# A change to a kernel

A Trainium2 kernel in raw Bass. Each change is traced through the code before it is run; then its result is given, and at the end why.

## The inputs

The reference program's inputs, by name, type and shape:

~~~text
L0_attn_x: float32 [4, 512, 128]
L0_attn_Wq: float32 [128, 144]
L0_attn_bq: float32 [144]
L0_attn_Wk: float32 [128, 128]
L0_attn_bk: float32 [128]
L0_attn_Wv: float32 [128, 128]
L0_attn_bv: float32 [128]
L0_attn_Wo: float32 [128, 128]
L0_attn_bo: float32 [128]
L0_attn_qn_w: float32 [8]
L0_attn_kn_w: float32 [8]
L0_ffn_Wr: float32 [128, 16]
L0_ffn_Wg: float32 [16, 128, 64]
L0_ffn_Wu: float32 [16, 128, 64]
L0_ffn_Wd: float32 [16, 64, 128]
L0_ffn_Sg: float32 [128, 128]
L0_ffn_Su: float32 [128, 128]
L0_ffn_Sd: float32 [128, 128]
L1_attn_Wq: float32 [128, 128]
L1_attn_Wk: float32 [128, 128]
L1_attn_Wv: float32 [128, 128]
L1_ffn_Wg: float32 [8, 128]
L1_ffn_W1: float32 [8, 352, 128]
L1_ffn_W2: float32 [8, 128, 352]
L1_ffn_W3: float32 [8, 352, 128]
~~~

## The kernel

This version passes the check below. Parts that the changes do not touch are left out, as marked.

~~~python
import concourse.bass as bass
from concourse import mybir
from contextlib import ExitStack
import struct
F32 = mybir.dt.float32
BF16 = mybir.dt.bfloat16
I32 = mybir.dt.int32
ACT = mybir.ActivationFunctionType
ALU = mybir.AluOpType
AXIS = mybir.AxisListType
B, N, D = 4, 512, 128
H, HD = 16, 8
P = 128
J = N // P
T = B * J
G, HG = 4, 4
VROW = H * (HD + 1) + 24
STACK = 9 * HD
MAXROWS = 3
SLOTS = 7
BANK = 512
HIDS = 5
PROBS = 3
LN_EPS = 1e-5
RMS_EPS = 1e-6
SCALE = float(HD) ** -0.5
TWO_ONES = struct.unpack("<f", b"\x80\x3f\x80\x3f")[0]
NOT_THERE = -1.0
TAKEN = -2.0
E = (16, 8)
Q = (12, 10)
NB = (48, 40)
CHUNKS = (1, 3)
ROWS = ((P,), (P, P, 96))
WROW = (256, 2 * 352 + 3 * P)
WBUF = (24, 6)
VGW = (160, 136)
def seq(A):
    return A % B
def schedule():
    at = []
    def put(time, *found):
        at.append((time, len(at), found))
    for A in range(2 * B):
        l, s = A // B, A % B
        put(4 * A + 0.3, "HAND", A)
        for g in range(G):
            t = 4 * A + g
            put(t - 1.75, "RF", A, g)
            for u in range(HG * J):
                put(t - 0.7 + u / 16, "M", A, g, u)
            put(t + 0.48, "NT", A, g)
            for j in range(J):
                for a in range(HG):
                    put(t + 0.95 + (HG * j + a) / 16, "E", A, g, j, a)
                put(t + 0.95 + 0.25 * (j + 1) + 0.15, "PV", A, g, j)
            put(t + 2.2, "PO", A, g)
            put(t + 2.35, "AT", A, g)
# ... lines 59 to 76 left out
            put(t + 0.5, "BO", A)
            put(t + 0.6, "SG", A)
            put(t + 0.6, "SU", A)
            put(t + 0.6, "GA", "SG", A)
            put(t + 1.1, "SD", A)
        else:
            put(t + 0.3, "VG", A, 0)
            put(t + 0.3, "VG", A, 1)
            for a in range(2):
                put(t + 0.35, "QK", A, a)
        for a in range(2):
            put(t + (0.85, 0.4)[l] + 0.05 * a, "HI", A, a)
            put(t + (0.9, 0.45)[l] + 0.05 * a, "PT", A, a)
        put(t + (1.2, 0.75)[l], "PW", A)
    for l in range(2):
        t = (2.95, 18.3)[l]
        put((0.0, 0.05)[l], "ZERO", l)
        put(t, "RT", l)
        put(t + 0.15, "RW", l)
        put(t + 0.5, "RK", l)
        put(t + 0.55, "SL", l)
        for k in range(T):
            put(t + 0.8 + 0.12 * k, "SC", l, k)
        step = (0.45, 0.6)[l]
        down = (0.5, 0.65)[l]
        for q in range(Q[l]):
            t = (6.2, 21.5)[l] + step * q
            for b in range(4 * q, 4 * q + 4):
                last_use = t + step * ((b - WBUF[l]) // 4 - q) + down
                put(max(t - 0.9, last_use + 0.02) if b >= WBUF[l] else t - 1.5, "WL", l, b)
            put(t - 0.6, "XL", l, q)
            put(t, "XG", l, q)
            if l == 0:
                put(t + 0.15, "GU", q)
                put(t + 0.15, "GA", "GU", q)
            else:
# ... lines 113 to 119 left out
        for k in range(T):
            put(t + 0.12 * k, "YG", l, k)
        for s in range(B):
            put(t + 0.48 * (s + 1) + 0.25, "YC", l, s)
    for s in range(B):
        put(30.7 + 0.01 * s if s < B - 1 else 99, "OUT", s)
    return [found for _, _, found in sorted(at)]
FILLS = {"XT", "QV", "QK", "VG", "SG", "SU", "SD", "RK", "XG", "GU", "GG", "UU", "DN",
         "M", "NT", "E", "AT", "OT", "OY"}
class Plan:
    def __init__(self):
        self.order = schedule()
        self.index = {stage: k for k, stage in enumerate(self.order)}
        self.ring, self.nth = {}, {}
        uses = [0] * SLOTS
        for stage in self.order:
            if stage[0] in FILLS:
                s = len(self.ring) % SLOTS
                self.ring[stage], self.nth[stage] = s, uses[s]
                uses[s] += 1
        self.gated = {stage[1:]: k for k, stage in enumerate(x for x in self.order if x[0] == "GA")}
    def before(self, a, b):
        return self.index[a] < self.index[b]
    def down_of(self, n):
        found = [a for a, k in self.gated.items() if k == n][0]
        return {"SG": ("SD", *found[1:]), "GU": ("DN", 0, *found[1:]), "GG": ("DN", 1, *found[1:2])}[found[0]]
def both_layers(nc, hbm):
    plan = Plan()
    with ExitStack() as ctx:
        def sb(name, shape, dt=F32):
            return ctx.enter_context(nc.sbuf_tensor(name, shape, dt))
        def sem(name):
            return ctx.enter_context(nc.semaphore(name))
# ... lines 153 to 179 left out
        rest = sb("rest", [P, 2, N])
# ... lines 181 to 185 left out
        q_stack = sb("q_stack", [STACK + MAXROWS, H, N], BF16)
# ... lines 187 to 192 left out
        mxT = sb("mxT", [3 * HG, 2, N], BF16)
# ... lines 194 to 214 left out
        place = sb("place", [P, T, E[0]])
        place_sum = sb("place_sum", [P, T])
        place_ab = sb("place_ab", [P, 2, T])
        index = [sb(f"index{l}", [P, 2, T], I32) for l in range(2)]
# ... lines 219 to 229 left out
        up = sb("up", [P, 2, N])
# ... lines 231 to 234 left out
        slot = [ctx.enter_context(nc.psum_tensor(f"slot{k}", [P, BANK], F32)) for k in range(SLOTS)]
        pv_ps = ctx.enter_context(nc.psum_tensor("pv_ps", [P, BANK], F32))
        full = [sem(f"full{k}") for k in range(SLOTS)]
        free = [sem(f"free{k}") for k in range(SLOTS)]
# ... lines 239 to 242 left out
        consts_set = sem("consts_set")
# ... lines 244 to 255 left out
        hi_done = sem("hi_done")
        parts_done = sem("parts_done")
        parts_out = [sem(f"{a}_parts_out") for a in "qk"]
        stack_in = [sem(f"stack_in{g}") for g in range(G)]
        v_done = sem("v_done")
        mxp_done = sem("mxp_done")
        mx_out = sem("mx_out")
        mx_in = [sem(f"mx_in{g}") for g in range(G)]
        p_used = sem("p_used")
        pv_out = sem("pv_out")
        xa_done = sem("xa_done")
        logits_done = sem("logits_done")
        exp_done = sem("exp_done")
# ... lines 269 to 283 left out
        def filled(stage):
            return full[plan.ring[stage]], plan.nth[stage] + 1
        def emptied(stage):
            return free[plan.ring[stage]], plan.nth[stage] + 1
        def free_of(stage):
            return free[plan.ring[stage]]
        def vacant(eng, stage):
            if plan.nth[stage]:
                eng.wait_ge(free[plan.ring[stage]], plan.nth[stage])
        def tiles(A):
            return slice(J * seq(A), J * seq(A) + J)
        def v_of(A, j, h):
            c0 = h * (HD + 1)
            return v[:, A % 2, j, c0:c0 + 32]
        block = ctx.enter_context(nc.Block())
        @block.sync
        def _(sp):
# ... lines 301 to 311 left out
            sp.dma_start(steps[:], hbm["steps"].partition_broadcast(P)).then_inc(loaded, 16)
            sp.dma_start(blocks[:], hbm["blocks"].partition_broadcast(P)).then_inc(loaded, 16)
            for l in range(2):
                sp.dma_start(tri[l][:].rearrange("p a b -> p (a b)"), hbm[f"tri{l}"].partition_broadcast(P))\
                  .then_inc(loaded, 16)
            sp.dma_start(w_att1[:], hbm["w_att1"]).then_inc(loaded, 16)
            for stage in plan.order:
                kind = stage[0]
                if kind == "ZERO":
                    l = stage[1]
                    if l == 0:
                        sp.wait_ge(consts_set, 3)
                    sp.dma_start(hbm[f"xs{l}"].rearrange("(b p) d -> p b d", p=P),
                                 zeros[:].unsqueeze(1).broadcast_to([P, NB[l], D])).then_inc(zeroed[l], 16)
                elif kind == "PW":
                    A = stage[1]
                    for a in range(2):
                        sp.wait_ge(parts_done, 2 * A + a + 1)
                        sp.dma_start(hbm["parts"][A, a].rearrange("k p t -> p k t"), parts[:, a])\
                          .then_inc(parts_out[a], 16)
                elif kind == "RF":
                    A, g = stage[1:]
                    if A == 0 and g == 0:
                        sp.wait_ge(consts_set, 4)
                    if A >= 1:
                        sp.wait_ge(p_used, ((A - 1) * G + g + 1) * J)
                    heads = slice(g * HG, (g + 1) * HG)
                    q_rows = hbm["parts"][A, 0].rearrange("k (d h) t -> (k d) h t", h=H)[:, heads, :]
                    sp.wait_ge(parts_out[0], 16 * (A + 1))
                    for b in range(3):
# ... lines 342 to 346 left out
                        sp.dma_start(k_stack[b * 3 * HD:(b + 1) * 3 * HD, heads, :],
                                     k_rows.unsqueeze(0).broadcast_to([3, HD, HG, N]))\
                          .then_inc(stack_in[g], 16)
                elif kind == "NT":
                    A, g = stage[1:]
                    sp.wait_ge(*emptied(stage))
                    sp.dma_start(hbm["maxima"][A, g], mxT[:, g % 2, :]).then_inc(mx_out, 16)
                    sp.wait_ge(mx_out, 16 * (A * G + g + 1))
                    sp.dma_start(q_stack[STACK:STACK + MAXROWS, g * HG:(g + 1) * HG, :],
                                 hbm["maxima"][A, g].rearrange("(a h) t -> a h t", h=HG)).then_inc(mx_in[g], 16)
                elif kind == "WL":
                    l, b = stage[1:]
                    if b == 0:
                        sp.wait_ge(expert_done, l + 1)
                        if l == 1:
                            sp.wait_ge(*filled(("DN", 0, Q[0] - 1)))
                    if b >= WBUF[l]:
                        sp.wait_ge(*filled(("DN", l, (b - WBUF[l]) // 4)))
                    e = sp.value_load(expert[l][0:1, b:b + 1], min_val=0, max_val=E[l] - 1)
                    sp.dma_start(wbuf[l][:, b % WBUF[l], :],
# ... lines 367 to 380 left out
                elif kind == "YS":
                    l, q = stage[1:]
                    sp.wait_ge(*emptied(("DN", l, q)))
                    sp.dma_start(hbm[f"ys{l}"][4 * q * P:4 * (q + 1) * P, :].rearrange("(b p) d -> p b d", p=P),
                                 ys[:, q % 2]).then_inc(ys_out[l][q % 2], 16)
# ... lines 386 to 390 left out
                      .then_inc(out_done, 16)
            sp.wait_ge(out_done, 16 * B)
        @block.tensor
        def _(pe):
            pe.wait_ge(first_in, 64)
            pe.wait_ge(consts_set, 4)
            for stage in plan.order:
                kind = stage[0]
                if stage in plan.ring:
                    ps = slot[plan.ring[stage]]
                    slot_full = full[plan.ring[stage]]
                    vacant(pe, stage)
                if kind == "XT":
                    A = stage[1]
# ... lines 405 to 408 left out
                elif kind == "QV":
                    A, j = stage[1:]
                    pe.wait_ge(*emptied(("XT", A)))
                    nc.tensor.matmul(ps[:, 0:2 * D + VGW[0]], xnT[:, A % 2, j * P:(j + 1) * P], w_tok[:],
                                     start=True, stop=True).then_inc(slot_full, 1)
                elif kind == "VG":
                    A, half = stage[1:]
# ... lines 416 to 435 left out
                elif kind in ("SG", "SU"):
                    A = stage[1]
# ... lines 438 to 440 left out
                    nc.tensor.matmul(ps[:, 0:N], w_shared[:, ("SG", "SU").index(kind), :], xnT[:, A % 2, :],
                                     start=True, stop=True).then_inc(slot_full, 1)
                elif kind == "SD":
                    A = stage[1]
# ... lines 445 to 502 left out
                elif kind == "M":
# ... lines 504 to 507 left out
                    nc.tensor.matmul(ps[:, 0:N], q_stack[0:STACK, h, j * P:(j + 1) * P], k_stack[0:STACK, h, :],
                                     start=True, stop=True).then_inc(slot_full, 1)
                elif kind == "NT":
                    A, g = stage[1:]
# ... lines 512 to 516 left out
                        last = nc.tensor.transpose(psb[0:3 * HG, j * P:(j + 1) * P],
                                                   mx_parts[:, g, j].rearrange("p a h -> p (a h)"), ident_b[:])
                    last.then_inc(slot_full, 1)
                elif kind == "E":
                    A, g, j, a = stage[1:]
                    if j == 0 and a == 0:
                        pe.wait_ge(mx_in[g], 16 * (A + 1))
                    h = g * HG + a
                    nc.tensor.matmul(ps[:, 0:N], k_stack[0:STACK + MAXROWS, h, j * P:(j + 1) * P], q_stack[:, h, :],
                                     start=True, stop=True).then_inc(slot_full, 1)
                elif kind == "PV":
                    A, g, j = stage[1:]
                    k = (A * G + g) * J + j
# ... lines 530 to 546 left out
                elif kind == "OT":
                    A = stage[1]
                    pe.wait_ge(*emptied(("AT", A, G - 1)))
                    for j in range(J):
                        last = nc.tensor.transpose(ps[:, j * P:(j + 1) * P], att[:, j, :], ident[:])
                    last.then_inc(slot_full, 1)
                elif kind == "OY":
                    A = stage[1]
                    pe.wait_ge(*emptied(("OT", A)))
                    for j in range(J):
                        last = nc.tensor.matmul(ps[:, j * D:(j + 1) * D], attT[:, j * P:(j + 1) * P], w_out[:],
                                                start=True, stop=True)
                    last.then_inc(slot_full, 1)
        @block.scalar
        def _(sc):
            sc.wait_ge(first_in, 64)
            for stage in plan.order:
                kind = stage[0]
                if stage in plan.ring:
                    ps = slot[plan.ring[stage]]
                    slot_free = free[plan.ring[stage]]
                if kind == "XT":
                    A = stage[1]
                    sc.wait_ge(*filled(stage))
                    nc.scalar.activation(xnT[:, A % 2, :], ps[:, 0:N], ACT.Copy).then_inc(slot_free, 1)
                elif kind == "QK":
                    A, a = stage[1:]
                    sc.wait_ge(*filled(stage))
                    if A >= 1:
                        sc.wait_ge(parts_done, 2 * (A - 1) + a + 1)
                    if A < B:
                        nc.scalar.activation(qk[:, a, :], ps[:, 0:N], ACT.Copy, scale=norm_w[:, a:a + 1])\
# ... lines 579 to 587 left out
                elif kind == "SS":
                    A = stage[1]
# ... lines 590 to 594 left out
                elif kind == "GS":
                    A = stage[1]
# ... lines 597 to 627 left out
                elif kind == "XG":
                    l, q = stage[1:]
                    sc.wait_ge(*filled(stage))
                    nc.scalar.activation(xgT[:, q % 2, :], ps[:, 0:N], ACT.Copy).then_inc(slot_free, 1)
                elif kind == "DN":
                    l, q = stage[1:]
                    sc.wait_ge(*filled(stage))
                    if q >= 2:
                        sc.wait_ge(ys_out[l][q % 2], 16 * (q // 2))
                    elif l == 1:
                        sc.wait_ge(ys_out[0][q % 2], 16 * (Q[0] // 2))
                    nc.scalar.activation(ys[:, q % 2].rearrange("p b d -> p (b d)"), ps[:, 0:N], ACT.Copy)\
                        .then_inc(slot_free, 1)
                elif kind == "NT":
                    A, g = stage[1:]
                    k = A * G + g
                    sc.wait_ge(*filled(stage))
                    if k >= 2:
                        sc.wait_ge(mx_out, 16 * (k - 1))
                    nc.scalar.activation(mxT[:, g % 2, :], ps[:].bitcast(BF16)[0:3 * HG, 0:N], ACT.Copy)\
                        .then_inc(slot_free, 1)
                elif kind == "E":
                    A, g, j, a = stage[1:]
                    sc.wait_ge(*filled(stage))
                    k = (A * G + g) * J + j
                    if a == 0 and k >= PROBS:
                        sc.wait_ge(p_used, k + 1 - PROBS)
                    nc.scalar.activation(probsT[:, k % PROBS, a, :], ps[:, 0:N], ACT.Exp, scale=SCALE).then_inc(slot_free, 1)
                elif kind == "PO":
                    A, g = stage[1:]
                    sc.wait_ge(p_used, (A * G + g + 1) * J)
                    nc.scalar.activation(pv_sb[:, g % 2, :], pv_ps[:], ACT.Copy).then_inc(pv_out, 1)
                elif kind == "OT":
                    sc.wait_ge(*filled(stage))
                    nc.scalar.activation(attT[:], ps[:, 0:N], ACT.Copy).then_inc(slot_free, 1)
        @block.vector
        def _(ve):
            used = [0]
            def link(ins):
                used[0] += 1
                ins.then_inc(dve_chain, 1)
                ve.wait_ge(dve_chain, used[0])
            nc.vector.memset(minus_half[:], -0.5).then_inc(consts_set, 1)
            nc.vector.memset(v[:], 1.0).then_inc(consts_set, 1)
            nc.vector.memset(zeros[:], 0.0).then_inc(consts_set, 1)
            nc.vector.memset(top2[:], NOT_THERE)
            nc.vector.memset(ones_b[:], 1.0)
            for l in range(2):
                nc.vector.memset(mask[l][:, T, :], 0.0)
                nc.vector.memset(probs[l][:], NOT_THERE)
            link(nc.vector.memset(hid[64:P], 0.0))
            ve.wait_ge(first_in, 64)
            nc.vector.tensor_copy(ident_b[:], ident[:]).then_inc(casts_set, 1)
            ve.wait_ge(x_in, 16)
            for stage in plan.order:
                kind = stage[0]
                if stage in plan.ring:
                    ps = slot[plan.ring[stage]]
                    slot_free = free[plan.ring[stage]]
                if kind == "LN":
                    A = stage[1]
                    if A == 1:
                        ve.wait_ge(x_rest_in, 16)
                    if A >= B:
                        ve.wait_ge(*emptied(("OY", A - B)))
                        ve.wait_ge(yc_done, A - B + 1)
                    for j in range(J):
# ... lines 695 to 700 left out
                elif kind == "XN":
                    A = stage[1]
# ... lines 703 to 722 left out
                elif kind == "SS":
                    A = stage[1]
# ... lines 725 to 727 left out
                elif kind == "NM":
                    A = stage[1]
# ... lines 730 to 734 left out
                elif kind == "GS":
                    A = stage[1]
# ... lines 737 to 748 left out
                elif kind == "SD":
                    A = stage[1]
# ... lines 751 to 754 left out
                elif kind == "OY":
                    A = stage[1]
# ... lines 757 to 762 left out
                elif kind == "XA":
                    A = stage[1]
# ... lines 765 to 768 left out
                elif kind == "YC":
                    l, s = stage[1:]
                    A = l * B + s
# ... lines 772 to 789 left out
                elif kind == "HAND":
                    A = stage[1]
# ... lines 792 to 847 left out
                    nc.vector.tensor_copy(rank[:, :, 0:e], slot[plan.ring["RK", l]][:, 0:(T + 1) * e]
                                          .rearrange("p (t e) -> p t e", e=e)).then_inc(free_of(("RK", l)), 1)
# ... lines 850 to 899 left out
        def _(gp):
            used = [0]
            def link(ins):
                used[0] += 1
                ins.then_inc(pool_chain, 1)
                gp.wait_ge(pool_chain, used[0])
            nc.gpsimd.memset(k_stack[64:96].rearrange("p h t -> p (h t)").bitcast(F32), TWO_ONES).then_inc(consts_set, 1)
            gp.wait_ge(consts_set, 4)
            for stage in plan.order:
                kind = stage[0]
                if kind == "LN":
                    A = stage[1]
                    gp.wait_ge(var_done, A + 1)
                    nc.gpsimd.tensor_tensor(rstd[:], var_eps[:], minus_half[:].broadcast_to([P, J]), ALU.pow)\
                        .then_inc(rstd_done, 1)
                elif kind == "BO":
                    A = stage[1]
                    gp.wait_ge(xn_done, A + 1)
                    if A == 0:
                        gp.wait_ge(loaded, 144)
                    nc.gpsimd.tensor_tensor(x[:, tiles(A), :], x[:, tiles(A), :],
                                            bias_out[:].unsqueeze(1).broadcast_to([P, J, D]), ALU.add).then_inc(bo_done, 1)
                elif kind == "SQ":
                    A = stage[1]
                    for j in range(J):
                        gp.wait_ge(*emptied(("QV", A, j)))
                    nc.gpsimd.tensor_tensor(squares[:].rearrange("p a t -> p (a t)"), qk_tok, qk_tok, ALU.mult)\
                        .then_inc(sq_done, 1)
                elif kind == "PT":
                    A, a = stage[1:]
                    gp.wait_ge(hi_done, 2 * A + a + 1)
                    link(nc.gpsimd.tensor_tensor(rest[:, a], qk[:, a], parts[:, a, 0], ALU.subtract))
                    link(nc.gpsimd.tensor_tensor(parts[:, a, 1], qk[:, a], parts[:, a, 0], ALU.subtract))
                    nc.gpsimd.tensor_tensor(parts[:, a, 2], rest[:, a], parts[:, a, 1], ALU.subtract)\
                        .then_inc(parts_done, 1)
                elif kind == "SC":
                    l, k = stage[1:]
                    if k == 0:
                        gp.wait_ge(zeroed[l], 16)
                        gp.wait_ge(index_done, l + 1)
                    for ab in range(2):
                        gp.indirect_dma_start(hbm[f"xs{l}"], bass.IndirectOffsetOnAxis(ap=index[l][:, ab, k:k + 1], axis=0),
                                              xn[:, k, :], None).then_inc(scattered[l], 16)
                elif kind == "YG":
                    l, k = stage[1:]
# ... lines 945 to 948 left out
                    if j == 0 and l * B + s >= 1:
                        gp.wait_ge(yc_done, l * B + s)
                    for ab in range(2):
                        gp.indirect_dma_start(yg[:, ab, j, :], None, hbm[f"ys{l}"],
                                              bass.IndirectOffsetOnAxis(ap=index[l][:, ab, k:k + 1], axis=0))\
                          .then_inc(yg_in[l], 16)
                elif kind == "GA":
                    source = stage[1:]
                    n = plan.gated[source]
                    rows = {"SG": P, "GU": 64, "GG": ROWS[1][source[2]] if source[0] == "GG" else 0}[source[0]]
                    gp.wait_ge(*emptied(source))
                    if source[0] != "GU":
                        gp.wait_ge(*emptied(({"SG": "SU", "GG": "UU"}[source[0]], *source[1:])))
                    if n >= HIDS:
                        gp.wait_ge(*filled(plan.down_of(n - HIDS)))
                    nc.gpsimd.tensor_tensor(hid[0:rows, n % HIDS, :], th[0:rows, n % 2, :], up[0:rows, n % 2, :], ALU.mult)\
                        .then_inc(h_done, 1)
                elif kind == "M" and stage[3] == HG * J - 1:
                    A, g = stage[1:3]
                    for u in range(HG * J):
                        gp.wait_ge(*emptied(("M", A, g, u)))
                    hi, mid, lo = (mx_parts[:, g, :, a, :] for a in range(3))
                    link(nc.gpsimd.tensor_scalar(mx_neg[:], mx[:, g].rearrange("p h j -> p j h"), -1.0, None, ALU.mult))
                    link(nc.gpsimd.tensor_copy(hi, mx_neg[:]))
                    link(nc.gpsimd.tensor_tensor(mx_rest[:], mx_neg[:], hi, ALU.subtract))
                    link(nc.gpsimd.tensor_copy(mid, mx_rest[:]))
                    nc.gpsimd.tensor_tensor(lo, mx_rest[:], mid, ALU.subtract).then_inc(mxp_done, 1)
def kernel(**inputs):
# ... lines 977 to 1013 left out
    given, hbm = {}, {}
    for name, z in arrays.items():
        z = np.ascontiguousarray(z)
        given[f"in_{name}"] = z
        hbm[name] = nc.dram_tensor(f"in_{name}", z.shape, mybir.dt.from_np(z.dtype), kind="ExternalInput").ap()
    hbm["parts"] = nc.dram_tensor("parts_hbm", (2 * B, 2, 3, P, N), BF16, kind="Internal").ap()
    hbm["maxima"] = nc.dram_tensor("maxima_hbm", (2 * B, G, 3 * HG, N), BF16, kind="Internal").ap()
    for l in range(2):
        hbm[f"xs{l}"] = nc.dram_tensor(f"xs{l}_hbm", (NB[l] * P, D), F32, kind="Internal").ap()
        hbm[f"ys{l}"] = nc.dram_tensor(f"ys{l}_hbm", (NB[l] * P, D), F32, kind="Internal").ap()
    hbm["out"] = nc.dram_tensor("out", (B, N, D), F32, kind="ExternalOutput").ap()
    both_layers(nc, hbm)
    r = run_bass_kernel_spmd(nc, [given], core_ids=[0])
    return r.results[0]["out"]
~~~

## The check

Each version is built for the chip and then run in the instruction-level simulator with its race detector on. The run must end, and the outputs must be finite and agree with the reference within bounds. A version can fail by a data race, a semaphore race, a deadlock, NaN or inf, wrong values, a read of memory that it has not written, or a refusal by the build. The simulator fills memory that was never written with NaN and refuses most reads of bytes that still belong to an earlier tile. The race detector takes semaphore waits and drains, with what follows from them, as order. Queue order serves between TensorE's matmuls and transposes, except in the row-tile case below; on another engine it does not order a compute instruction's write after an earlier compute instruction's read, whatever the distance. It also counts as data races, when nothing orders them, two engines on one PSUM bank and 32-partition quadrant, reads included; two matmuls from different row tiles of one tiling mode into one bank and quadrant; and two Pool instructions in which different Q7 cores both read or both write the same 16 partitions, the cores being counted from each operand's start partition. A wait on an engine's compute instruction covers its earlier compute instructions. Most reads of SBUF or PSUM bytes last written under another tensor's name are refused, padding included.

## Change 1, to the kernel above

~~~diff
--- before.py
+++ after.py
@@ -37,10 +37,10 @@
 VGW = (160, 136)
 def seq(A):
     return A % B
-def schedule():
-    at = []
-    def put(time, *found):
-        at.append((time, len(at), found))
+def moments():
+    at = {}
+    def put(time, *stage):
+        at[stage] = time
     for A in range(2 * B):
         l, s = A // B, A % B
         put(4 * A + 0.3, "HAND", A)
@@ -49,6 +49,7 @@
             put(t - 1.75, "RF", A, g)
             for u in range(HG * J):
                 put(t - 0.7 + u / 16, "M", A, g, u)
+            put(t + 0.3, "MP", A, g)
             put(t + 0.48, "NT", A, g)
             for j in range(J):
                 for a in range(HG):
@@ -80,8 +81,8 @@
             put(t + 0.6, "GA", "SG", A)
             put(t + 1.1, "SD", A)
         else:
-            put(t + 0.3, "VG", A, 0)
-            put(t + 0.3, "VG", A, 1)
+            for half in range(2):
+                put(t + 0.3, "VG", A, half)
             for a in range(2):
                 put(t + 0.35, "QK", A, a)
         for a in range(2):
@@ -97,13 +98,11 @@
         put(t + 0.55, "SL", l)
         for k in range(T):
             put(t + 0.8 + 0.12 * k, "SC", l, k)
-        step = (0.45, 0.6)[l]
-        down = (0.5, 0.65)[l]
+        step, down = ((0.45, 0.5), (0.6, 0.65))[l]
         for q in range(Q[l]):
             t = (6.2, 21.5)[l] + step * q
             for b in range(4 * q, 4 * q + 4):
-                last_use = t + step * ((b - WBUF[l]) // 4 - q) + down
-                put(max(t - 0.9, last_use + 0.02) if b >= WBUF[l] else t - 1.5, "WL", l, b)
+                put(t - 1.5, "WL", l, b)
             put(t - 0.6, "XL", l, q)
             put(t, "XG", l, q)
             if l == 0:
@@ -123,26 +122,261 @@
             put(t + 0.48 * (s + 1) + 0.25, "YC", l, s)
     for s in range(B):
         put(30.7 + 0.01 * s if s < B - 1 else 99, "OUT", s)
-    return [found for _, _, found in sorted(at)]
-FILLS = {"XT", "QV", "QK", "VG", "SG", "SU", "SD", "RK", "XG", "GU", "GG", "UU", "DN",
-         "M", "NT", "E", "AT", "OT", "OY"}
+    return at
+class Task:
+    def __init__(self, engine, stage, wanted, holds, lasts, needs):
+        self.engine, self.stage, self.wanted = engine, stage, wanted
+        self.holds, self.lasts, self.needs = holds, lasts, needs
+        self.end = None
+FREED_BY = {"XT": "ACT", "QV": "DVE", "VG": "DVE", "QK": "ACT", "SG": "DVE", "SU": "ACT", "SD": "DVE", "RK": "DVE",
+            "XG": "ACT", "GU": "DVE", "GG": "DVE", "UU": "ACT", "DN": "ACT", "M": "DVE", "NT": "ACT", "E": "ACT",
+            "AT": "DVE", "OT": "ACT", "OY": "DVE"}
+AT_ONCE = {"M": 3, "E": 3}
+def freer(stage):
+    kind = stage[0]
+    if kind in ("SG", "GU", "GG"):
+        return "DVE", ("GA", *stage)
+    if kind == "RK":
+        return "DVE", ("SL", stage[1])
+    return FREED_BY[kind], stage
+def gated_order(at):
+    found = sorted((time, stage[1:]) for stage, time in at.items() if stage[0] == "GA")
+    return [stage for _, stage in found]
+def tasks():
+    at = moments()
+    gated = gated_order(at)
+    place = {stage: n for n, stage in enumerate(gated)}
+    found = {}
+    latest = {}
+    def add(engine, stage, holds, lasts, *needs, chain=None):
+        needs = [need for need in needs if need]
+        if chain:
+            if (engine, chain) in latest:
+                needs.append(latest[engine, chain])
+            latest[engine, chain] = (engine, stage)
+        found[engine, stage] = Task(engine, stage, at[stage], holds, lasts, needs)
+    def down_of(n):
+        kind, *rest = gated[n]
+        return {"SG": ("SD", *rest), "GU": ("DN", 0, *rest), "GG": ("DN", 1, *rest[:1])}[kind]
+    pe, act, dve, pool, sp = "PE", "ACT", "DVE", "POOL", "SP"
+    for A in range(2 * B):
+        l, s = A // B, A % B
+        new = A >= 1
+        x_ready = [(dve, ("OY", A - B)), (dve, ("YC", 0, s))] if l else []
+        add(dve, ("LN", A), 1.75, 1.8, *x_ready, new and (dve, ("XN", A - 1)))
+        add(pool, ("LN", A), 1.05, 1.1, (dve, ("LN", A)))
+        add(dve, ("XN", A), 1.1, 1.25, (pool, ("LN", A)), A == B and (pool, ("SC", 0, T - 1)), chain="XN")
+        users = []
+        if A >= 2:
+            if A - 2 < B:
+                users = [(pe, ("QV", A - 2, j)) for j in range(J)] + [(pe, ("SG", A - 2)), (pe, ("SU", A - 2))]
+            else:
+                users = [(pe, ("VG", A - 2, k)) for k in range(2)] + [(pe, ("QK", A - 2, k)) for k in range(2)]
+        add(pe, ("XT", A), 0.43, 0.7, (dve, ("XN", A)), *users, chain="XT")
+        add(act, ("XT", A), 0.5, 0.66, (pe, ("XT", A)))
+        if l == 0:
+            for j in range(J):
+                before = [(pe, ("QK", A - 1, a)) for a in range(2)] + [(dve, ("SS", A - 1))] if new and j == 0 else []
+                add(pe, ("QV", A, j), 0.7, 0.9, (act, ("XT", A)), *before, chain="QV")
+                add(dve, ("QV", A, j), 0.6, 0.7, (pe, ("QV", A, j)), chain="QV")
+            add(pool, ("SQ", A), 2.1, 2.2, (dve, ("QV", A, J - 1)), new and (pool, ("PT", A - 1, 1)))
+            add(dve, ("SS", A), 1.15, 1.25, (pool, ("SQ", A)), new and (dve, ("NM", A - 1)))
+            add(act, ("SS", A), 3.0, 3.1, (dve, ("SS", A)), new and (dve, ("NM", A - 1)))
+            add(dve, ("NM", A), 2.2, 2.3, (act, ("SS", A)))
+            for a in range(2):
+                add(pe, ("QK", A, a), 0.43, 0.7, (dve, ("NM", A)), chain="QK")
+            add(act, ("GS", A), 0.25, 0.3, (dve, ("QV", A, J - 1)), chain="GS")
+            add(dve, ("GS", A), 0.2, 0.3, (act, ("GS", A)))
+            add(pool, ("BO", A), 1.25, 1.3, (dve, ("XN", A)), chain="BO")
+            add(dve, ("SD", A), 0.65, 0.75, (pe, ("SD", A)), (pool, ("BO", A)))
+        else:
+            for half in range(2):
+                add(pe, ("VG", A, half), 0.47, 0.7, (act, ("XT", A)), chain="VG")
+                add(dve, ("VG", A, half), 0.4, 0.5, (pe, ("VG", A, half)), chain="VG")
+            for a in range(2):
+                add(pe, ("QK", A, a), 0.86, 1.1, (act, ("XT", A)), chain="QK")
+        for a in range(2):
+            add(act, ("QK", A, a), 0.5, 0.66, (pe, ("QK", A, a)), new and (pool, ("PT", A - 1, a)), chain="QK")
+            add(act, ("HI", A, a), 0.53, 0.68, (act, ("QK", A, a)), new and (sp, ("PW", A - 1)), chain="HI")
+            add(pool, ("PT", A, a), 3.6, 3.7, (act, ("HI", A, a)), chain="PT")
+        add(sp, ("PW", A), 0.9, 4.0, (pool, ("PT", A, 0)), (pool, ("PT", A, 1)), chain="PW")
+        values = [(dve, ("QV", A, J - 1))] if l == 0 else [(dve, ("VG", A, half)) for half in range(2)]
+        add(dve, ("HAND", A), 0.45, 0.55, *values, A >= 2 and (pe, ("PV", A - 2, G - 1, J - 1)), chain="HAND")
+        for g in range(G):
+            k = A * G + g
+            add(sp, ("RF", A, g), 3.4, 5.6, (sp, ("PW", A)), new and (pe, ("PV", A - 1, g, J - 1)), chain="RF")
+            for u in range(HG * J):
+                add(pe, ("M", A, g, u), 0.216, 0.45, u == 0 and (sp, ("RF", A, g)), chain="M")
+                add(dve, ("M", A, g, u), 0.62, 0.75, (pe, ("M", A, g, u)), chain="M")
+            add(pool, ("MP", A, g), 1.7, 1.75, (dve, ("M", A, g, HG * J - 1)), chain="MP")
+            add(pe, ("NT", A, g), 0.25, 0.5, (pool, ("MP", A, g)), chain="NT")
+            k2 = ((k - 2) // G, (k - 2) % G)
+            add(act, ("NT", A, g), 0.5, 0.65, (pe, ("NT", A, g)), k >= 2 and (sp, ("NT", *k2)), chain="NT")
+            add(sp, ("NT", A, g), 0.75, 3.2, (act, ("NT", A, g)), chain="NT")
+            for j in range(J):
+                n = k * J + j
+                for a in range(HG):
+                    add(pe, ("E", A, g, j, a), 0.216, 0.45, (sp, ("NT", A, g)), chain="E")
+                    old = n - PROBS
+                    used = (pe, ("PV", old // (G * J), old // J % G, old % J)) if old >= 0 else None
+                    add(act, ("E", A, g, j, a), 0.51, 0.66, (pe, ("E", A, g, j, a)), used, chain="E")
+                add(pe, ("PV", A, g, j), 1.07, 1.3, *[(act, ("E", A, g, j, a)) for a in range(HG)], (dve, ("HAND", A)),
+                    j == 0 and k >= 1 and (act, ("PO", (k - 1) // G, (k - 1) % G)),
+                    j == 0 and k >= 2 and (pe, ("AT", *k2)), chain="PV")
+            add(act, ("PO", A, g), 0.5, 0.66, (pe, ("PV", A, g, J - 1)), chain="PO")
+            add(pe, ("AT", A, g), 0.43, 0.7, (act, ("PO", A, g)), chain="AT")
+            free_att = []
+            if g == 0 and new:
+                free_att = [(pe, ("OT", A - 1)) if A - 1 < B else (dve, ("XA", A - 1))]
+            add(dve, ("AT", A, g), 0.75, 0.85, (pe, ("AT", A, g)), l == 0 and (dve, ("GS", A)), *free_att, chain="AT")
+        if l == 0:
+            add(pe, ("OT", A), 0.43, 0.7, (dve, ("AT", A, G - 1)), new and (pe, ("OY", A - 1)))
+            add(act, ("OT", A), 0.5, 0.66, (pe, ("OT", A)))
+            add(pe, ("OY", A), 0.92, 1.15, (act, ("OT", A)))
+            add(dve, ("OY", A), 0.65, 0.75, (pe, ("OY", A)), (dve, ("SD", A)))
+        else:
+            add(dve, ("XA", A), 0.65, 0.75, (dve, ("AT", A, G - 1)))
+            add(sp, ("OUT", s), 0.4, 4.0, (dve, ("XA", A)), (dve, ("YC", 1, s)))
+    for l in range(2):
+        e = E[l]
+        add(sp, ("ZERO", l), 0.4, 16.0)
+        logits = [(dve, ("QV", A, J - 1)) for A in range(B)] if l == 0 else \
+            [(dve, ("VG", A, half)) for A in range(B, 2 * B) for half in range(2)]
+        add(dve, ("RT", l), 0.9, 1.0, *logits)
+        add(act, ("RT", l), 0.4, 0.5, (dve, ("RT", l)))
+        add(dve, ("RW", l), 6.5, 6.6, (act, ("RT", l)))
+        add(pe, ("RK", l), 1.3, 1.6, (dve, ("RW", l)))
+        add(dve, ("SL", l), 7.0, 7.1, (pe, ("RK", l)))
+        for k in range(T):
+            add(pool, ("SC", l, k), 1.96, 4.0, (dve, ("SL", l)), (sp, ("ZERO", l)), chain="SC")
+        for b in range(NB[l]):
+            over = b - WBUF[l]
+            add(sp, ("WL", l, b), 1.15, (3.3, 6.0)[l], (dve, ("SL", l)), over >= 0 and (pe, ("DN", l, over // 4)),
+                l == 1 and b == 0 and (pe, ("DN", 0, Q[0] - 1)), chain="WL")
+        for q in range(Q[l]):
+            old = (pe, ("XG", l, q - 2)) if q >= 2 else (pe, ("XG", 0, Q[0] - 2 + q)) if l else (pe, ("QK", B - 1, 1))
+            add(sp, ("XL", l, q), 0.4, 3.5, (pool, ("SC", l, T - 1)), old, chain="XL")
+            users = [] if q < 2 else [(pe, ("GU", q - 2))] if l == 0 else \
+                [(pe, (kind, q - 2, c)) for kind in ("GG", "UU") for c in range(3)]
+            if l == 1 and q < 2:
+                users = [(pe, ("GU", Q[0] - 2 + q))]
+            add(pe, ("XG", l, q), 0.43, 0.7, (sp, ("XL", l, q)), *users, chain="XG")
+            add(act, ("XG", l, q), 0.5, 0.66, (pe, ("XG", l, q)), chain="XG")
+            add(pe, ("DN", l, q), (0.92, 2.8)[l], (1.2, 3.1)[l],
+                *[(pool, ("GA", *stage)) for stage in gated
+                  if stage == ("GU", q) and l == 0 or stage[:2] == ("GG", q) and l == 1], chain="DN")
+            stored = (sp, ("YS", l, q - 2)) if q >= 2 else (sp, ("YS", 0, Q[0] - 2 + q)) if l else None
+            add(act, ("DN", l, q), 0.5, 0.66, (pe, ("DN", l, q)), stored, chain="DN")
+            add(sp, ("YS", l, q), 0.42, 3.3, (act, ("DN", l, q)), chain="YS")
+        for k in range(T):
+            s = k // J
+            before = (dve, ("YC", l, s - 1)) if s else (dve, ("YC", 0, B - 1)) if l else None
+            add(pool, ("YG", l, k), 1.92, 4.0, *[(sp, ("YS", l, q)) for q in range(Q[l])], before, chain="YG")
+        for s in range(B):
+            add(dve, ("YC", l, s), 2.1, 2.2, (pool, ("YG", l, J * s + J - 1)), l == 0 and (dve, ("SD", s)), chain="YC")
+    for n, stage in enumerate(gated):
+        kind, *rest = stage
+        free = [(pool, ("GA", *gated[n - 2]))] if n >= 2 else []
+        older = (pe, down_of(n - HIDS)) if n >= HIDS else None
+        if kind == "SG":
+            up = ("SU", *rest)
+            source = (act, ("XT", rest[0]))
+            for part in (stage, up):
+                add(pe, part, 0.86, 1.1, source, chain="gated")
+        elif kind == "GU":
+            up = None
+            q = rest[0]
+            add(pe, stage, 0.92, 1.2, (act, ("XG", 0, q)), (sp, ("WL", 0, 4 * q + 3)), chain="gated")
+        else:
+            q, c = rest
+            up = ("UU", *rest)
+            for part in (stage, up):
+                add(pe, part, 0.92, 1.2, (act, ("XG", 1, q)), (sp, ("WL", 1, 4 * q + 3)), chain="gated")
+        add(act, stage, 0.5 if up else 1.0, 0.66 if up else 1.2, (pe, stage), *free, chain="gated")
+        if up:
+            add(act, up, 0.5, 0.66, (pe, up), *free, chain="gated")
+        add(dve, ("GA", *stage), 0.62, 0.75, (act, stage), (pe, stage), chain="gated")
+        add(pool, ("GA", *stage), 1.3, 1.35, (dve, ("GA", *stage)), up and (act, up), older, chain="gated")
+        if kind == "SG":
+            add(pe, ("SD", *rest), 0.92, 1.2, (pool, ("GA", *stage)))
+    return found, gated
+def engine_orders():
+    found, gated = tasks()
+    waiting = {key: set(task.needs) for key, task in found.items()}
+    after = {key: [] for key in found}
+    for key, task in found.items():
+        for need in waiting[key]:
+            after[need].append(key)
+    ready = {engine: [] for engine in ("PE", "ACT", "DVE", "POOL", "SP")}
+    number = {key: k for k, key in enumerate(found)}
+    for key, left in waiting.items():
+        if not left:
+            ready[key[0]].append(key)
+    frees = {freer(stage): stage for engine, stage in found if engine == "PE" and stage[0] in FILLS}
+    busy = {engine: 0.0 for engine in ready}
+    ends = []
+    orders = {engine: [] for engine in ready}
+    ring, open_slots, held = {}, list(range(SLOTS)), {}
+    now = 0.0
+    while True:
+        moved = True
+        while moved:
+            moved = False
+            for engine in ready:
+                if busy[engine] > now:
+                    continue
+                could = ready[engine]
+                if engine == "PE":
+                    could = [key for key in could if key[1][0] not in FILLS or
+                             open_slots and held.get(key[1][0], 0) < AT_ONCE.get(key[1][0], SLOTS)]
+                if not could:
+                    continue
+                key = min(could, key=lambda k: (found[k].wanted, number[k]))
+                ready[engine].remove(key)
+                task = found[key]
+                busy[engine] = now + task.holds
+                ends.append((now + task.lasts, key))
+                orders[engine].append(key[1])
+                if engine == "PE" and key[1][0] in FILLS:
+                    ring[key[1]] = open_slots.pop(0)
+                    held[key[1][0]] = held.get(key[1][0], 0) + 1
+                moved = True
+        if not ends:
+            break
+        later = [time for time in busy.values() if time > now] + [time for time, _ in ends]
+        now = min(time for time in later if time > now) if any(time > now for time in later) else now
+        done = [entry for entry in ends if entry[0] <= now]
+        ends = [entry for entry in ends if entry[0] > now]
+        for _, key in sorted(done):
+            found[key].end = now
+            if key in frees:
+                stage = frees[key]
+                open_slots.append(ring[stage])
+                held[stage[0]] -= 1
+            for other in after[key]:
+                waiting[other].discard(key)
+                if not waiting[other]:
+                    ready[other[0]].append(other)
+    left = [key for key, task in found.items() if task.end is None]
+    assert not left, left[:10]
+    return orders, ring, gated, now
+FILLS = set(FREED_BY)
 class Plan:
     def __init__(self):
-        self.order = schedule()
-        self.index = {stage: k for k, stage in enumerate(self.order)}
-        self.ring, self.nth = {}, {}
+        self.orders, self.ring, gated, self.span = engine_orders()
+        self.gated_stages = gated
+        self.gated = {stage: n for n, stage in enumerate(gated)}
+        self.nth = {}
         uses = [0] * SLOTS
-        for stage in self.order:
-            if stage[0] in FILLS:
-                s = len(self.ring) % SLOTS
-                self.ring[stage], self.nth[stage] = s, uses[s]
-                uses[s] += 1
-        self.gated = {stage[1:]: k for k, stage in enumerate(x for x in self.order if x[0] == "GA")}
+        for stage in self.orders["PE"]:
+            if stage in self.ring:
+                self.nth[stage] = uses[self.ring[stage]]
+                uses[self.ring[stage]] += 1
     def before(self, a, b):
-        return self.index[a] < self.index[b]
+        return self.orders["DVE"].index(a) < self.orders["DVE"].index(b)
     def down_of(self, n):
-        found = [a for a, k in self.gated.items() if k == n][0]
-        return {"SG": ("SD", *found[1:]), "GU": ("DN", 0, *found[1:]), "GG": ("DN", 1, *found[1:2])}[found[0]]
+        kind, *rest = self.gated_stages[n]
+        return {"SG": ("SD", *rest), "GU": ("DN", 0, *rest), "GG": ("DN", 1, *rest[:1])}[kind]
 def both_layers(nc, hbm):
     plan = Plan()
     with ExitStack() as ctx:
@@ -259,7 +493,6 @@
         stack_in = [sem(f"stack_in{g}") for g in range(G)]
         v_done = sem("v_done")
         mxp_done = sem("mxp_done")
-        mx_out = sem("mx_out")
         mx_in = [sem(f"mx_in{g}") for g in range(G)]
         p_used = sem("p_used")
         pv_out = sem("pv_out")
@@ -315,7 +548,7 @@
                 sp.dma_start(tri[l][:].rearrange("p a b -> p (a b)"), hbm[f"tri{l}"].partition_broadcast(P))\
                   .then_inc(loaded, 16)
             sp.dma_start(w_att1[:], hbm["w_att1"]).then_inc(loaded, 16)
-            for stage in plan.order:
+            for stage in plan.orders["SP"]:
                 kind = stage[0]
                 if kind == "ZERO":
                     l = stage[1]
@@ -350,10 +583,9 @@
                 elif kind == "NT":
                     A, g = stage[1:]
                     sp.wait_ge(*emptied(stage))
-                    sp.dma_start(hbm["maxima"][A, g], mxT[:, g % 2, :]).then_inc(mx_out, 16)
-                    sp.wait_ge(mx_out, 16 * (A * G + g + 1))
-                    sp.dma_start(q_stack[STACK:STACK + MAXROWS, g * HG:(g + 1) * HG, :],
-                                 hbm["maxima"][A, g].rearrange("(a h) t -> a h t", h=HG)).then_inc(mx_in[g], 16)
+                    for a in range(MAXROWS):
+                        sp.dma_start(q_stack[STACK + a:STACK + a + 1, g * HG:(g + 1) * HG, :],
+                                     mxT[a * HG:(a + 1) * HG, g % 2, :]).then_inc(mx_in[g], 16)
                 elif kind == "WL":
                     l, b = stage[1:]
                     if b == 0:
@@ -394,7 +626,7 @@
         def _(pe):
             pe.wait_ge(first_in, 64)
             pe.wait_ge(consts_set, 4)
-            for stage in plan.order:
+            for stage in plan.orders["PE"]:
                 kind = stage[0]
                 if stage in plan.ring:
                     ps = slot[plan.ring[stage]]
@@ -520,7 +752,7 @@
                 elif kind == "E":
                     A, g, j, a = stage[1:]
                     if j == 0 and a == 0:
-                        pe.wait_ge(mx_in[g], 16 * (A + 1))
+                        pe.wait_ge(mx_in[g], 16 * MAXROWS * (A + 1))
                     h = g * HG + a
                     nc.tensor.matmul(ps[:, 0:N], k_stack[0:STACK + MAXROWS, h, j * P:(j + 1) * P], q_stack[:, h, :],
                                      start=True, stop=True).then_inc(slot_full, 1)
@@ -560,7 +792,7 @@
         @block.scalar
         def _(sc):
             sc.wait_ge(first_in, 64)
-            for stage in plan.order:
+            for stage in plan.orders["ACT"]:
                 kind = stage[0]
                 if stage in plan.ring:
                     ps = slot[plan.ring[stage]]
@@ -643,7 +875,7 @@
                     k = A * G + g
                     sc.wait_ge(*filled(stage))
                     if k >= 2:
-                        sc.wait_ge(mx_out, 16 * (k - 1))
+                        sc.wait_ge(mx_in[(k - 2) % G], 16 * MAXROWS * ((k - 2) // G + 1))
                     nc.scalar.activation(mxT[:, g % 2, :], ps[:].bitcast(BF16)[0:3 * HG, 0:N], ACT.Copy)\
                         .then_inc(slot_free, 1)
                 elif kind == "E":
@@ -679,7 +911,7 @@
             ve.wait_ge(first_in, 64)
             nc.vector.tensor_copy(ident_b[:], ident[:]).then_inc(casts_set, 1)
             ve.wait_ge(x_in, 16)
-            for stage in plan.order:
+            for stage in plan.orders["DVE"]:
                 kind = stage[0]
                 if stage in plan.ring:
                     ps = slot[plan.ring[stage]]
@@ -905,7 +1137,7 @@
                 gp.wait_ge(pool_chain, used[0])
             nc.gpsimd.memset(k_stack[64:96].rearrange("p h t -> p (h t)").bitcast(F32), TWO_ONES).then_inc(consts_set, 1)
             gp.wait_ge(consts_set, 4)
-            for stage in plan.order:
+            for stage in plan.orders["POOL"]:
                 kind = stage[0]
                 if kind == "LN":
                     A = stage[1]
@@ -963,8 +1195,8 @@
                         gp.wait_ge(*filled(plan.down_of(n - HIDS)))
                     nc.gpsimd.tensor_tensor(hid[0:rows, n % HIDS, :], th[0:rows, n % 2, :], up[0:rows, n % 2, :], ALU.mult)\
                         .then_inc(h_done, 1)
-                elif kind == "M" and stage[3] == HG * J - 1:
-                    A, g = stage[1:3]
+                elif kind == "MP":
+                    A, g = stage[1:]
                     for u in range(HG * J):
                         gp.wait_ge(*emptied(("M", A, g, u)))
                     hi, mid, lo = (mx_parts[:, g, :, a, :] for a in range(3))
@@ -1017,7 +1249,6 @@
         given[f"in_{name}"] = z
         hbm[name] = nc.dram_tensor(f"in_{name}", z.shape, mybir.dt.from_np(z.dtype), kind="ExternalInput").ap()
     hbm["parts"] = nc.dram_tensor("parts_hbm", (2 * B, 2, 3, P, N), BF16, kind="Internal").ap()
-    hbm["maxima"] = nc.dram_tensor("maxima_hbm", (2 * B, G, 3 * HG, N), BF16, kind="Internal").ap()
     for l in range(2):
         hbm[f"xs{l}"] = nc.dram_tensor(f"xs{l}_hbm", (NB[l] * P, D), F32, kind="Internal").ap()
         hbm[f"ys{l}"] = nc.dram_tensor(f"ys{l}_hbm", (NB[l] * P, D), F32, kind="Internal").ap()
~~~

### Trace

1. Hunks in order.
- `schedule()` becomes `moments()`, a dict from stage to time. It gains a stage `"MP"`, and the `WL` times become `t - 1.5`.
- `Task`, `FREED_BY`, `AT_ONCE`, `tasks()` and `engine_orders()` are new: a small list scheduler giving each engine its own stage order and each PSUM fill a slot.
- `Plan` takes `orders`, `ring` and `gated` from it and counts `nth` over the PE order. `before` looks only in the DVE order.
- Semaphore `mx_out` and DRAM `maxima` are removed. SP `NT` makes three SBUF-to-SBUF DMAs from `mxT` to `q_stack`, each adding 16 to `mx_in[g]`.
- PE `E` waits `16 * MAXROWS * (A + 1)`, and ACT `NT` waits on `mx_in` of k-2.
- The five engine loops walk their own orders, and Pool's maxima split hangs on `"MP"`.

2. Are the new DMA operands legal? The destination is `q_stack[72+a:73+a, 4g:4g+4, :]`, 1x4x512. The source is `mxT[4a:4a+4, g%2, :]`, 4x512. Both have 2048 bf16 elements and both step partitions in dim 0 only. Ranks differ, but `k_stack[b * 3 * HD:...]` (24x4x512) already takes a 3x8x4x512 source, so ranks need not agree. No cast is made, so SP may issue it. Rows of `mxT` follow `"p a h -> p (a h)"`, row 4a+h; source partition h goes to head 4g+h of row 72+a. Row a=2, h=3 is partition 11, the last of 12. The old `"(a h) t -> a h t"` gave the same placement.

3. Do the `mx_in` counts agree? Each (A,g) adds 48. For A=0, E waits 48; A=3, 192; A=7, 384. Could DMAs of A+1 fill in for those of A? SP `NT` (1,0) waits for ACT `NT` (1,0), k=4. ACT at k=2 waited `mx_in[0]` >= 48, so all three DMAs of (0,0) had landed. In general k+4 comes after k+2 on ACT, as `chain="NT"` keeps. No partial counts mix.

4. Is `mxT[:, g%2]` overwritten while the DMA reads it? ACT k=2 waits `mx_in[0]` >= 48*(0//4+1)=48; k=5 waits `mx_in[3]` >= 48; k=31 waits `mx_in[1]` (k-2=29, A=7) >= 384. That is exactly the DMA group of the same parity. The removed `mx_out` waits covered the HBM round trip and this reuse; the round trip is gone and the reuse is closed by this line.

5. Are rows 72 to 74 of `q_stack` overwritten while the E matmuls of A-1 read them? SP `RF` (A,g) waits `p_used >= ((A-1)*G+g+1)*J`; for (1,0) that is 4. PV (0,0,3) is behind every E of (0,0) in PE completion order. SP `NT` (A,g) follows because it needs M, which needs RF. The rows of `k_stack` opposite them are set by the Pool memset, awaited in SP's first `RF`, which the chain keeps first. `ZERO` 0 (0.0) precedes `ZERO` 1 (0.05), both ready at time 0, so the `consts_set` wait still leads.

6. Can the separate orders deadlock? Every order comes from one simulated run in which a task starts only after its needs end. A wait outside the model is what could close a cycle. Printed waits against needs:
- SP `PW`: both `PT`, present. `RF`: PV of A-1, present. `WL`: `SL`, DN((b-WBUF)//4), and DN(0,11) at l=1 b=0, all present.
- WL (1,6..9) needs DN (1,0), while GG of q=1 needs WL (1,7): forward only.
- ACT `DN`: `YS` (q-2), or YS (0,10)/(0,11) for layer 1, where 16*(12//2)=96 equals six stores per parity. `E`: PV n-3. `PO`: PV j=3. All present.
- Pool `SQ`, `PT`, `BO`, `GA`, `MP`, `YG`: present. GA's `older` is `down_of(n - HIDS)`; three GG chunks per q put n-5 at an earlier q, so no self-wait.
- DVE `LN` at A>=4: `OY` and `YC`, present.

7. Slots: `ring` is given in PE issue order, and a slot reopens when `freer` ends. `nth` counts uses in that same order. Third use of a slot: nth=2, `vacant` waits free>=2, consumer adds the third, `emptied` waits 3. PE does not refill before the free, so no count is reached early. SG, GU and GG reopen on the DVE `GA` task, while Pool waits `emptied(source)`; this agrees. RK reopens at `SL`, whose code holds the `free_of(("RK", l))` increment. M and E are capped at 3 each, leaving one of seven slots.

8. Counting semaphores under reordering: does any count stand for a different stage now? `parts_done` and `hi_done` need A,a order: chains "PT" and "HI". `p_used`: chain "PV". `pv_out`: chain "PO". `h_done`: the gated chain. `yc_done`: chain "YC", with layer 1 after layer 0. `var_done`: LN needs XN (A-1). `bo_done`: chain "BO". All stay in sequence.

9. Buffer reuse that once rested on the global order.
- `xnT[:, A%2]`: ACT waits on filled XT(A), and PE puts XT(A) after QV, SG, SU (or VG, QK) of A-2.
- `xgT`: XG(q) on PE follows GU or GG/UU of q-2, also across layers.
- `pv_sb`: PV(k) follows AT(k-2), and PO waits on PV(k).
- `rest[:, a]`: ACT QK waits `parts_done` of A-1, then HI, then PT. `squares`: DVE QV(A) follows SS(A-1), since PE QV(A,0) needs it.
- `mx_rest`, `mx_neg`: the next MP's first `link` waits on a later Pool operation, covering the unlinked `lo`. `mx` and `mx_parts` of A-1 are behind `RF`.

10. `att`: DVE AT(A,0) needs PE OT(A-1) in the model, but PE AT(A,0) carries no such need. If the DVE code relies on filled AT alone, PE order must have OT(A-1) first. OT(A-1) becomes ready after AT(A-1,3) and has the smaller wanted time, while AT(A,0) must still follow PO(A,0). The likely order holds; the DVE AT lines are left out.

11. With priorities only, layer 0's front end runs ahead of attention. Gate outputs and the values `HAND` moves must then be held per sequence, or be reused too early. HAND needs PV (A-2,3,3), fitting `v[:, A % 2]`. The source tensors are left out. `before` on DVE raises only if a non-DVE stage is asked; its callers are left out too.

12. Weighing: the riskiest new access is the direct DMA from `mxT` to `q_stack`, closed by ACT's `mx_in[(k - 2) % G]` wait and SP's `p_used` wait. The remaining risk lies in implicit orders among unprinted DVE, ACT and PE lines. No printed line leads to a failure, so the forecast is a pass with moderate confidence.

Verdict before the run: it passes the check (chance of passing: 68 in 100).

### Result

The version failed with a semaphore race.

~~~text
SemaphoreRace: SP (I-68) waits for semaphore $118 consts_set >= 3, which can be met by Pool (I-10302) (incremented it to 1), DVE (I-8381) (incremented it to 2), DVE (I-8382) (incremented it to 3) and also by DVE (I-8381) (incremented it to 2), DVE (I-8382) (incremented it to 3), DVE (I-8383) (incremented it to 4): on hardware the wait may pass after either.
~~~

## Trying a fix

SP's first `ZERO` waits `consts_set >= 3`, meant to cover DVE's `zeros` memset. But the semaphore has four increments: three DVE memsets (`minus_half`, `v`, `zeros`) and Pool's memset of `k_stack[64:96]`. Pool plus the first two DVE memsets make 3, so the DMA may read `zeros` before it is written. Nothing orders Pool against DVE here. In the old order `RF` (0,0), at 0 - 1.75, stood before `ZERO` 0 at 0.0, so SP had already waited for 4. `engine_orders()` starts `ZERO` 0, which has no needs, at time 0, while `RF` needs `PW`; step 5 took that wait as sufficient. The repair here makes the count name all four increments, at the wait itself: reordering stages would leave it dependent on an earlier wait. The other printed waits on `consts_set` already say 4.

~~~diff
--- before.py
+++ after.py
@@ -554,5 +554,5 @@
                     l = stage[1]
                     if l == 0:
-                        sp.wait_ge(consts_set, 3)
+                        sp.wait_ge(consts_set, 4)
                     sp.dma_start(hbm[f"xs{l}"].rearrange("(b p) d -> p b d", p=P),
                                  zeros[:].unsqueeze(1).broadcast_to([P, NB[l], D])).then_inc(zeroed[l], 16)
~~~

Four is the total of the printed increments, so only all of them together meet the wait, and the `zeros` memset is among them. Neither DVE's three memsets nor Pool's memset waits on SP, so no deadlock is added. `ZERO` 1 follows `ZERO` 0 on SP and is covered too. The main risk is a second fault behind this one, since unprinted DVE, ACT and PE lines may also have rested on the old common order; a pass is moderately likely. Chance of passing: 66 in 100.

The patched version failed with a data race.

~~~text
RaceCondition: Single-core race (core 0)
WRITE(rest) without proper synchronization with prior op READ(rest) which is Pool instruction #24, but this WRITE is only synchronized with Pool instructions through #23.
Prior Instruction I-10346 :  PL TensorTensor wait:S[pool_chain]>=4 out=[dt.bfloat16@parts_set+2560:[[3072, 128], [1, 512]]] in=[dt.float32@rest_set+512:[[1024, 128], [1, 512]], dt.bfloat16@parts_set+2048:[[3072, 128], [1, 512]]] op=AluOpType.subtract  update:S[parts_done]++1
Current Instruction I-10354 :  PL TensorTensor wait:S[free6]>=3 out=[dt.float32@rest_set:[[1024, 128], [1, 1024]]] in=[dt.float32@xg_set:[[1024, 128], [1, 1024]], dt.float32@xg_set:[[1024, 128], [1, 1024]]] op=AluOpType.mult  update:S[sq_done]++1
~~~

### A second try, on top of the first

The first fault is gone; another that it hid now shows. Prior instruction #24 is the last subtract of a `PT` with a = 1: it reads `rest` from 512 and adds to `parts_done`. The current one is `SQ`, a multiply that writes all 1024 elements of `rest`, so `squares` is likely a view of `rest`. That subtract alone in `PT` is not linked, and `SQ` waits only on `emptied(("QV", A, j))`, so Pool is known only through #23. `tasks()` puts `SQ` (A) behind `PT` (A-1,1), but that is only queue order. The old order likely had a linked Pool instruction between. `PT` (A-1,1) makes the 2A-th addition to `parts_done`, so `SQ` must wait for 2A. `PT` after `PT` is covered by the other half's links, and `MP` by its own.

~~~diff
--- before.py
+++ after.py
@@ -1154,4 +1154,6 @@
                 elif kind == "SQ":
                     A = stage[1]
+                    if A >= 1:
+                        gp.wait_ge(parts_done, 2 * A)
                     for j in range(J):
                         gp.wait_ge(*emptied(("QV", A, j)))
~~~

For A=1 the wait is 2, for A=3 it is 6: exactly the additions of `PT` up to (A-1,1), which the model's need for `SQ` already places earlier on Pool, so no deadlock follows. Later additions come from Pool after this wait, so the count cannot be met by another stage. What remains is the unprinted lines: `att`, the `xg` view that `SQ` reads, or DVE reuse could hold another lost order. A pass is somewhat likelier than not. Chance of passing: 62 in 100.

The patched version passed the check.

The pass confirms both waits under the check; the patched version was not run on a chip. The first wait was tested alone, the second only on top of it. Both faults are cured and the change is kept. `SQ` gives up the start it could make on some Q7 cores while others finish `PT`; a Pool wait on `parts_done` right behind the last subtract of `PT` would likely serve too, but that was not tried. That a linked Pool instruction once stood between was a guess.

## Why change 1 failed

For a wait for at least a count, an uncounted increment is safe when ordered after the wait or after the increments counted. Pool's is ordered after neither, and only the full total leaves none uncounted. Before the change, the stronger wait in `RF` came first.

The second rule is the check's: on an engine other than TensorE, queue order does not order a compute instruction's write after an earlier compute instruction's read. What stood between the two Pool instructions before is likely a linked stage, but the times of `SQ` are left out.

The Trainium skill's overview says that engines run in parallel and synchronize only through semaphores, so the premature read of `zeros` is possible on a chip too (not run). For the second pair, the skill's GPSIMD page has each core finish its share before it starts the next instruction. Both operands span the same 128 partitions, so harm there looks unlikely, and the second wait may do little more there than meet the check's rule.

The trace in hindsight. Step 5 went wrong. The chain `"RF"` orders `RF` stages among themselves and does not set them against `ZERO`. The step noticed that `ZERO` 0 leads but took its wait as sound without counting who increments the semaphore.

Step 8 asked the right question, whether a count stands for something else now, but listed only stage semaphores and left `consts_set` out. Step 6 compared waits with needs only to find a cycle, so `ZERO`, which has a wait on `consts_set` and no need for it, was not examined.

Step 9 named `rest` and `squares` side by side as separate buffers. The definition of `squares` is left out, so the overlap came to light only in the second message. Still, `tasks()` gives `SQ` a need for `PT` (A-1,1) while the printed `SQ` has no wait for `parts_done`. Step 6's "present" is true of the printed waits of `SQ`, each of which has a need; the step did not look for a need without a wait.

Step 12 then said that no printed line leads to a failure, which is false: the wait in `ZERO`, the four increments and the needs of `ZERO` are all printed. The recounted `mx_in` values of steps 3 and 4 (48, 192, 384) hold.

To carry over. When a change reorders the stages on one engine, recheck each wait for at least a count that leaves increments of its semaphore uncounted: each of those is safe when ordered after the wait or after the increments that it counts, or when an earlier wait already covers all of them. Recheck also each pair of conflicting accesses on that engine that only other stages between them kept in order. An earlier wait may have been what made either safe.
